# A change to a kernel

A Trainium2 kernel in Tile. Each change is traced through the code before it is run; then its result is given, and at the end why.

## The inputs

From the reference program:

~~~python
kernel_name = 'mk_conv_seq_d2_conv_nchw384_93e2cc'
def setup_inputs(seed: int = 0):
    np.random.seed(seed)
    _w = jnp.asarray
    def _rec_inputs():
        import jax
        import jax.numpy as jnp
        _gk = jax.random.key(seed)
        x = 7.572e-06 + 1 * jax.random.normal(jax.random.fold_in(_gk, 1), (32, 384, 28, 28), jnp.float32)
        return x
    x = _rec_inputs()
    def _L0_conv_setup():
        import jax, jax.numpy as jnp
        import numpy as np
        C = 384
        H = 4 * C
        EPS_LN = 1e-06
        EPS_GRN = 1e-06
        key = jax.random.key(seed)
        ks = jax.random.split(key, 8)
        x = jax.random.normal(ks[0], (32, C, 28, 28), dtype=jnp.float32)
        dw_w = jax.random.normal(ks[1], (C, 1, 7, 7), dtype=jnp.float32) * 0.02
        dw_b = jnp.zeros((C,), dtype=jnp.float32)
        ln_g = jnp.ones((C,), dtype=jnp.float32)
        ln_b = jnp.zeros((C,), dtype=jnp.float32)
        w1 = jax.random.normal(ks[2], (C, H), dtype=jnp.float32) * 0.02
        b1 = jnp.zeros((H,), dtype=jnp.float32)
        grn_g = jnp.zeros((H,), dtype=jnp.float32)
        grn_b = jnp.zeros((H,), dtype=jnp.float32)
        w2 = jax.random.normal(ks[3], (H, C), dtype=jnp.float32) * 0.02
        b2 = jnp.zeros((C,), dtype=jnp.float32)
        return {'x': x, 'dw_w': dw_w, 'dw_b': dw_b, 'ln_g': ln_g, 'ln_b': ln_b, 'w1': w1, 'b1': b1, 'grn_g': grn_g, 'grn_b': grn_b, 'w2': w2, 'b2': b2}
    _L0_conv_all = _L0_conv_setup()
    _L0_conv_in = {k: v for k, v in _L0_conv_all.items() if k in ('dw_w', 'dw_b', 'ln_g', 'ln_b', 'w1', 'b1', 'grn_g', 'grn_b', 'w2', 'b2', )}
    del _L0_conv_all
    def _L1_conv_setup():
        import jax, jax.numpy as jnp
        import numpy as np
        B, C, H, W_SP = (32, 384, 64, 64)
        R = 8
        STD = 0.02
        key = jax.random.key(seed)
        ks = jax.random.split(key, 6)
        return {'x': jax.random.normal(ks[0], (B, C, H, W_SP), dtype=jnp.float32), 'W1': jax.random.normal(ks[1], (R, C), dtype=jnp.float32) * STD, 'W2_1': jax.random.normal(ks[2], (R, C // R), dtype=jnp.float32) * STD, 'W2_2': jax.random.normal(ks[3], (R,), dtype=jnp.float32) * STD, 'W3': jax.random.normal(ks[4], (R, C), dtype=jnp.float32) * STD, 'Wfc': jax.random.normal(ks[5], (C, 3 * R), dtype=jnp.float32) * STD}
    _L1_conv_all = _L1_conv_setup()
    _L1_conv_in = {k: v for k, v in _L1_conv_all.items() if k in ('W1', 'W2_1', 'W2_2', 'W3', 'Wfc', )}
    del _L1_conv_all
    return {
        "x": x,
        "L0_conv_dw_w": _L0_conv_in["dw_w"],
        "L0_conv_dw_b": _L0_conv_in["dw_b"],
        "L0_conv_ln_g": _L0_conv_in["ln_g"],
        "L0_conv_ln_b": _L0_conv_in["ln_b"],
        "L0_conv_w1": _L0_conv_in["w1"],
        "L0_conv_b1": _L0_conv_in["b1"],
        "L0_conv_grn_g": _L0_conv_in["grn_g"],
        "L0_conv_grn_b": _L0_conv_in["grn_b"],
        "L0_conv_w2": _L0_conv_in["w2"],
        "L0_conv_b2": _L0_conv_in["b2"],
        "L1_conv_W1": _L1_conv_in["W1"],
        "L1_conv_W2_1": _L1_conv_in["W2_1"],
        "L1_conv_W2_2": _L1_conv_in["W2_2"],
        "L1_conv_W3": _L1_conv_in["W3"],
        "L1_conv_Wfc": _L1_conv_in["Wfc"],
    }
~~~

## The kernel

This version passes the check below. Parts that the changes do not touch are left out, as marked.

~~~python
from contextlib import ExitStack
import concourse.bass as bass
import concourse.tile as tile
from concourse import mybir
from concourse.masks import make_identity
from concourse._compat import with_exitstack
F32 = mybir.dt.float32
AF = mybir.ActivationFunctionType
ALU = mybir.AluOpType
AX = mybir.AxisListType
P = 128
C = 384
CB = C // P
FF = 4 * C
FB = FF // P
HW = 28
NT = HW * HW
NH = NT // 2
RH = HW // 2
R = 8
EPS = 1e-6
RW = 4
NJ = HW // RW
PW = P // RW
XC = 32
TC = 8
YC = 16
NB = P // XC
REACH = 3 * PW
MW = P + 2 * REACH
T0 = P - REACH
# ... lines 32 to 38 stand in the diff
    ("r", None, "q", "2b", ALU.subtract),
    ("s", None, "r", "2a", ALU.subtract),
    ("t", None, "0b", "q", ALU.add),
    ("u", None, "t", "0a", ALU.add),
    ("v", None, "u", "2a", ALU.subtract),
    ("w", "1b", "0b", "1b", ALU.add),
    ("x", "0a", "v", "w", ALU.subtract),
    ("z", "0b", "v", "2b", ALU.subtract),
)
UPSTEPS = (
    ("p", "+20-21", "B", 1, (("B", "copy", "2b"),)),
    ("s", "-02", "C", 1, (("C", "copy", "0a"),)),
    ("x", "+20", "A", 1, (("A", "copy", "2a"),)),
# ... lines 52 to 64 left out
NS = len(UPSTEPS)
# ... lines 66 to 150 left out
NQ4 = NT // 4
SLOTS = 15
UD = 2
TURNED = 10
UG = 5
def terms(text):
    return [
        (1 if text[i] == "+" else -1, int(text[i + 1]), text[i + 2])
        for i in range(0, len(text), 3)
    ]
@with_exitstack
def convnext_gate_kernel(
# ... lines 163 to 167 left out
    w1: bass.AP,
    fvec: bass.AP,
    w2: bass.AP,
    aw: bass.AP,
    w22: bass.AP,
    wfcT: bass.AP,
    out: bass.AP,
):
    nc = tc.nc
    B = x.shape[0]
    N = NJ * B
    const = ctx.enter_context(tc.tile_pool(name="const", bufs=1))
    dram = ctx.enter_context(tc.tile_pool(name="dram", bufs=1, space=bass.MemoryType.DRAM))
# ... lines 181 to 196 stand in the diff
    gate = const.tile([P, NQ, R], F32, name="gate")
    fct = const.tile([P, CB, NQ, R], F32, name="fct")
    eps_t = const.tile([P, 1], F32, name="eps_t")
    nc.gpsimd.memset(eps_t, EPS)
    yip = ctx.enter_context(tc.tile_pool(name="yip", bufs=1))
    yis = {}
    ws = const.tile([P, CB * FF], F32, name="ws")
    NU1 = 6
    u1_tiles = []
    def load_u1(t, i):
        n = len(u1_tiles) % NU1
        w = ws[:, n * UG * P : (n + 1) * UG * P].rearrange("p (g c) -> p g c", c=P)
        nc.sync.dma_start(w, u1d[t, :, i : i + UG, :])
        u1_tiles.append(w)
        return w
    first_u1 = {}
    NA = len(FORMS) - 1
# ... lines 214 to 263 stand in the diff
            f"{k}{'ab'[h]}": acc[:, k, h * NH : (h + 1) * NH] for k in range(CB) for h in range(2)
        }
        ns = len(FORMS) - 1
        if b == 1:
            n = -(-ns * NH // (KD * NQ4))
            reserved.extend(slots[SLOTS - n :])
            del slots[SLOTS - n :]
            aft = d_room[:, (SLOTS - n) * KD * NQ4 :]
            af = [aft[:, n * NH : (n + 1) * NH] for n in range(ns)]
        else:
            af = [room_af[:, n, :] for n in range(ns)]
        n = 0
        for name, place, in0, in1, op in FORMS:
            if place and name == "w":
                d = o[place]
            else:
                d = af[n]
                n += 1
            tc.keep_in_program_order(eng.tensor_tensor(d, o[in0], o[in1], op))
            o[name] = d
    with ExitStack() as one:
        tp = one.enter_context(tc.tile_pool(name="tp", bufs=1))
        xtp = one.enter_context(tc.tile_pool(name="xtp", bufs=2))
        ufp = one.enter_context(tc.tile_pool(name="ufp", bufs=3))
# ... lines 288 to 295 stand in the diff
            n = 1
            for d in shape:
                n *= d
            t = scr[:parts, nscr : nscr + n]
            nscr += n
            if len(shape) == 1:
                return t
            names = "abc"[: len(shape)]
            return t.rearrange(
                f"p ({' '.join(names)}) -> p {' '.join(names)}", **dict(zip(names, shape))
            )
        dww = scratch([CB, 49])
        nc.sync.dma_start(dww, dw_w.rearrange("(cb p) t -> p cb t", p=P))
        tab = ws[:, : CB * FL].rearrange("p (cb m) -> p cb m", m=FL)
        dwb = tp.tile([P, C], F32, name="dwb")
# ... lines 311 to 328 left out
        NK = C // TC
        def load_t(s, parts=1):
            base = fs[s * TC // P]
            n = TC // parts
            for i in range(parts):
                nc.sync.dma_start(
                    tmat[s % NT2][:, i * n : (i + 1) * n, :].rearrange("p c m -> p (c m)"),
                    bass.AP(
                        tensor=base.tensor,
                        offset=base.offset + (s * TC % P + i * n) * FL,
# ... lines 339 to 341 left out
        NPAD = 3
        xpad = [tp.tile([P, HW, PW], F32, name=f"xpad_{i}") for i in range(NPAD)]
        for t in xpad:
            nc.gpsimd.memset(t[:, :, HW:], 0.0)
        NX = C // XC
# ... lines 347 to 352 stand in the diff
            k, g = divmod(i, NG)
            n = i % NXI
            t = xis[i] = xi_last if n == NXI - 1 else room[:, n * NT : (n + 1) * NT]
            base = x[g * NB, k * XC : k * XC + 1, :]
            nc.sync.dma_start(
                t,
                bass.AP(
                    tensor=base.tensor,
                    offset=base.offset,
                    ap=[[NT, XC], [C * NT, NB], [1, NT]],
                ),
            )
        def pad_x(i):
            dst = xpad[i % NPAD][:, :, :HW]
# ... lines 367 to 372 left out
        def turn_x(i, h, xt, eng=nc.vector):
            g = i % NG
            xv = xt.rearrange("p c (j b) -> p j c b", j=NJ)
            j0, j1 = 4 * h, min(NJ, 4 * h + 4)
            pt = psx.tile([P, 4, P], F32, tag="pt", name=f"pt_{i}_{h}")
            for j in range(j0, j1):
                keep(
                    nc.tensor.transpose(
                        pt[:, j - j0, :],
                        xpad[i % NPAD][:, j * RW : (j + 1) * RW, :].rearrange("p r w -> p (r w)"),
                        ident,
                    )
                )
            dst = xv[:, j0:j1, :, g * NB : (g + 1) * NB]
            src = pt[:, : j1 - j0, :].rearrange("p j (c q) -> p j c q", q=NB)
            if eng is nc.vector:
                eng.tensor_copy(dst, src)
            else:
# ... lines 391 to 399 stand in the diff
            nc.vector.tensor_scalar(gate[:, :CB, :], awt[:, 0], 1.0 / NT, None, ALU.mult)
            nc.vector.tensor_copy(gate[:, 2 * CB :, :], awt[:, 1])
            for cb in range(CB):
                nc.vector.tensor_scalar(
                    grp[:, cb, :], w22b, w21_t[:, cb : cb + 1], None, ALU.mult
                )
            G = C // R
            nc.gpsimd.affine_select(
                out=grp_a, in_=grp, pattern=[[P, CB], [-G, R]], compare_op=ALU.is_ge,
                fill=0.0, base=0, channel_multiplier=1,
            )
            nc.gpsimd.affine_select(
                out=gate[:, CB : 2 * CB, :], in_=grp_a, pattern=[[-P, CB], [G, R]],
                compare_op=ALU.is_ge, fill=0.0, base=G - 1, channel_multiplier=-1,
            )
            pf = psx.tile([P, 4, P], F32, tag="pt", name="pf").rearrange("p a b -> p (a b)")
            for cb in range(CB):
                nc.tensor.transpose(
                    pf[:, cb * 3 * R : (cb + 1) * 3 * R], wfc[:, cb * P : (cb + 1) * P],
                    ident[: 3 * R, : 3 * R],
                )
            for v in range(3):
                q0, nq = v * CB, CB
                nc.vector.tensor_copy(
                    fct[:, :, q0 : q0 + nq, :],
                    pf[:, : CB * 3 * R]
                    .rearrange("p (cb v r) -> p cb v r", cb=CB, v=3)[:, :, v, :]
                    .unsqueeze(2)
                    .to_broadcast([P, CB, nq, R]),
# ... lines 429 to 441 stand in the diff
                pad_x(i)
                if i + AHEAD < GT:
                    load_x(i + AHEAD)
        for i in range(AHEAD):
            load_x(i)
        xt = new_xt(0)
        for i in range(NG):
            pad_x(i)
            if i == 0:
                load_t(0, 2)
                nc.sync.dma_start(dwb, cvec[0:1, :].broadcast_to([P, C]))
            if i == NG - 2:
                for cb in range(CB):
# ... lines 455 to 460 left out
            if i + AHEAD < GT:
                load_x(i + AHEAD)
            for h in range(2):
# ... lines 464 to 470 stand in the diff
            U2 - 3: (
# ... lines 472 to 479 stand in the diff
            9: (wfc, wfcT),
# ... lines 481 to 493 stand in the diff
                    po = pc[:, ci, :N]
                    xc = xt[:, s % SK * TC + c, :]
# ... lines 496 to 502 stand in the diff
                keep(nc.tensor.matmul(po, t[:, c, P : 2 * P], xc, start=True, stop=False))
                keep(
                    nc.tensor.matmul(lo, t[:, c, 2 * P : T0 + MW], after, start=False, stop=False)
# ... lines 506 to 541 stand in the diff
            plan[n * (STEPS_K - 2) // (2 * NG)].append(n)
        def spread(k, q, xn):
            for n in plan[q]:
                g, h = divmod(n, 2)
                i = k * NG + g
# ... lines 547 to 583 stand in the diff
                if s == 0:
                    for i in range(2, 4):
                        nc.gpsimd.tensor_copy(tmat[i][:, 0, :1], xpad[i % NPAD][:, 0, :1])
                        if i == 2:
                            load_t(i)
                load_t(s + 3)
# ... lines 590 to 645 stand in the diff
            i = s - U1
            if 0 <= i < NS:
                form_w(f"u1_{i}", w1v, UPSTEPS[i][1], u1d[:, :, i, :].rearrange("t p c -> p t c"))
            for i in range(ND):
                if s != U2 + i * (NK - 2 - U2) // ND:
                    continue
                form_w(
                    f"u2_{i}", w2v, STEPS[i][1],
                    u2d[i // UD].rearrange("p (u t c) -> p u t c", u=UD, c=P)[:, i % UD],
                )
    up2 = ctx.enter_context(tc.tile_pool(name="up2", bufs=1))
# ... lines 657 to 664 stand in the diff
    dp = ctx.enter_context(tc.tile_pool(name="dp", bufs=1))
    d_room = dp.tile([P, SLOTS * KD * NQ4], F32, name="d_room")
    all_slots = [
        d_room[:, i * KD * NQ4 : (i + 1) * KD * NQ4].rearrange("p (t n) -> p t n", n=NQ4)
# ... lines 669 to 671 left out
    psz = ctx.enter_context(tc.tile_pool(name="psz", bufs=8, space=bass.MemoryType.PSUM))
    def bank(name):
        return psz.tile([P, 512], F32, tag="pz", name=name)
# ... lines 675 to 709 stand in the diff
        junk = junkp.tile([P, NT], F32, tag="junk", name=f"junk_{b}_{f}")
        nc.scalar.activation(junk, ys[b][:, f, :], AF.Square, accum_out=ssqs[b][:, f : f + 1])
    def up(b, hooks):
        o = feats.pop(b)
        ym = ys[b] = yp.tile([P, FB, NT], F32, tag="y", name=f"y_{b}")
        wts, banks, zs = {}, {}, {}
        for t2 in range(0, KT, 2):
            for i, (opnd, _, bk, first, acts) in enumerate(UPSTEPS):
                for t in (t2, t2 + 1):
                    if i % UG == 0:
                        wts[t] = first_u1.pop((t, i), None) or load_u1(t, i)
# ... lines 721 to 765 left out
    def scale(b, f, eng=nc.scalar):
        y = ys[b][:, f, :]
        affine(eng, y, y, gscs[b][:, f : f + 1], gb_t[:, f : f + 1])
        scaled[b, f % 4] = scaled.get((b, f % 4), 0) + 1
    scaled, USES, last_spare = {}, {}, []
    for name in [x for d in SUMS for x in (d[1], d[3])] + [step[0] for step in STEPS]:
        USES[name] = USES.get(name, 0) + 1
    def sums(b):
        if b not in ops:
            yv = ys[b].rearrange("p (t k) n -> p t k n", k=4)
            o = {
                f"{k}{'abcd'[q]}": (yv[:, :, k, q * NQ4 : (q + 1) * NQ4], False)
                for k in range(4)
                for q in range(4)
            }
            spare = last_spare if b >= B - 2 else []
# ... lines 782 to 789 stand in the diff
                    more[:, i * n : (i + 1) * n].rearrange("p (t n) -> p t n", n=NQ4)
                    for i in range(more.shape[1] // n)
                ]
            ops[b] = o, dict(USES), spare, list(SUMS)
        o, uses, spare, todo = ops[b]
        while todo:
            name, a, sign, c = todo[0]
            if any(x[0] != "s" and scaled.get((b, int(x[0])), 0) < KD for x in (a, c)):
                return
            if slots:
                d = slots.pop(0), True
            elif spare:
# ... lines 802 to 817 left out
    def used(b, name):
        o, uses, spare, _ = ops[b]
# ... lines 820 to 823 left out
    def down(b, hooks):
        xt = x_tiles.pop(b)
        sums(b)
        o, _, _, todo = ops[b]
        st = smp.tile([P, NQ], F32, tag="st", name=f"st_{b}")
        stq = smp.tile([P, 3, CB, 4], F32, tag="stq", name=f"stq_{b}")
        left, acc_left = {}, {}
# ... lines 831 to 836 left out
        for i, (opnd, _, bk, reads) in enumerate(STEPS):
# ... lines 838 to 841 left out
            first = bk not in banks
            if first:
                banks[bk] = bank(f"pz_{b}_{bk}")
            pz = banks[bk]
            for t in range(KD):
                nc.tensor.matmul(
                    pz[:, :NQ4],
                    wt[:, i % UD, t, :],
                    o[opnd][0][:, t, :],
                    start=(first and t == 0),
                    stop=(t == KD - 1),
                    skip_group_check=True,
                )
# ... lines 855 to 879 stand in the diff
        gates[b] = xt, st
    def gate_store(b):
        xt, st = gates.pop(b)
        ov = out[b].rearrange("(cb p) n -> p cb n", p=P)
        n = NQ * R
        zt = smp.tile([P, NQ, R], F32, tag="zt", name=f"zt_{b}", bufs=1)
        nc.gpsimd.tensor_tensor(zt, gate, st.unsqueeze(2).to_broadcast([P, NQ, R]), ALU.mult)
        pa = bank(f"pa_{b}")
# ... lines 888 to 890 left out
        lt = smp.tile([P, CB, n], F32, tag="lt", name=f"lt_{b}", bufs=1)
# ... lines 892 to 897 left out
        for cb in range(CB):
# ... lines 899 to 905 left out
    HF = FB // 2
    V, A = nc.vector, nc.scalar
    order = [4 * t + k for k in SCALED for t in range(KD)]
    def adder():
        hooks = {}
        def at(step, fn, *args):
            hooks.setdefault(step, []).append(lambda: fn(*args))
# ... lines 913 to 915 left out
    def within(b):
        hooks, at = adder()
# ... lines 918 to 932 stand in the diff
        elif b == 1:
# ... lines 934 to 946 stand in the diff
            at((2, 0), sums, p)
            at((2, 12), sums, p)
        else:
            for i, f in enumerate(order[HF:]):
                at((0, 5 + 2 * i), scale, p, f)
            for i in range(0, 13, 6):
                at((0, 4 + i), sums, p)
        if b != 1:
            for m in range(HF):
                at((2, 2 + 4 * m), gelu, b, m)
            for m in range(squared(b)):
# ... lines 958 to 970 stand in the diff
        n = b + 1
        last = n == B - 1
# ... lines 973 to 985 stand in the diff
            for f in range(g0, FB):
                at(part((f - g0) // 3), gelu, n, f)
            s0 = squared(n)
            for f in range(s0, FB):
                at(part((1 if last else 3) + (f - s0) // 2), square, n, f)
        if n < B:
            at(part(4 if last else 9), grn, n)
        if b >= 1 and not last:
            at(part(11) if n < B else ND - 8, gate_store, b - 1)
        if n < B:
            at(part(11) if b else 0, load_x, n)
        if last:
            for i, f in enumerate(order):
                at(part(4 + i // 3), scale, n, f, V if i % 3 == 2 else A)
            for i in range(part(7), ND):
                at(i, sums, n)
            if b >= 1:
                at(part(9), gate_store, b - 1)
        elif n < B:
# ... lines 1005 to 1010 stand in the diff
        up(1, within(1))
        slots += reserved
# ... lines 1013 to 1017 left out
def kernel(**inputs):
# ... lines 1019 to 1024 left out
    B = x.shape[0]
# ... lines 1026 to 1041 left out
    args = [
        nc.dram_tensor(k, v.shape, mybir.dt.from_np(v.dtype), kind="ExternalInput").ap()
        for k, v in arrays.items()
    ]
    args.append(nc.dram_tensor("out_0", (B, C, NT), F32, kind="ExternalOutput").ap())
# ... lines 1047 to 1050 left out
~~~

## The check

Each version is built for the chip and then run in the instruction-level simulator with its race detector on. The run must end, and the outputs must be finite and agree with the reference within bounds. A version can fail by a data race, a semaphore race, a deadlock, NaN or inf, wrong values, a read of memory that it has not written, or a refusal by the build. The simulator fills memory that was never written with NaN and refuses most reads of bytes that still belong to an earlier tile. Tile gives a tile its slot at its first write; tiles of one tag take their slots in the order in which the code first writes them, while other ready work may be reordered; a deadlock over slots is found when the kernel is built. The race detector takes semaphore waits and drains, with what follows from them, as order. Queue order serves between TensorE's matmuls and transposes, except in the row-tile case below; on another engine it does not order a compute instruction's write after an earlier compute instruction's read, whatever the distance. It also counts as data races, when nothing orders them, two engines on one PSUM bank and 32-partition quadrant, reads included; two matmuls from different row tiles of one tiling mode into one bank and quadrant; and two Pool instructions in which different Q7 cores both read or both write the same 16 partitions, the cores being counted from each operand's start partition. A wait on an engine's compute instruction covers its earlier compute instructions. Most reads of SBUF or PSUM bytes last written under another tensor's name are refused, padding included.

## Change 1, to the kernel above

~~~diff
--- before.py
+++ after.py
@@ -32,7 +32,9 @@
 SN = 6 * PW + 7
 S0 = T0 + REACH + P - 1 - 3 * PW - 3
 FL = S0 + SN
-NLAST = XC // YC
+YR = NJ * PW
+SQ = 4
+NQD = P // PW
 FORMS = (
     ("p", None, "2b", "1b", ALU.subtract),
     ("q", None, "1a", "1b", ALU.add),
@@ -181,16 +183,17 @@
     smp = ctx.enter_context(tc.tile_pool(name="smp", bufs=3))
     fs = [dram.tile([P + 1, FL], F32, name=f"fs_{cb}") for cb in range(CB)]
     NY = C // YC
-    yd = dram.tile([P, NY - NLAST, B, NJ * YC], F32, name="yd")
+    yd = dram.tile([P, C, YR], F32, name="yd")
+    rsd = [dram.tile([P, YR], F32, name=f"rsd_{i}") for i in range(2)]
     u1d = dram.tile([KT, P, NS, P], F32, name="u1d")
     u2d = dram.tile([ND // UD, P, UD * KD * P], F32, name="u2d")
-    yl = dram.tile([P, NLAST, B, NJ * YC], F32, name="yl")
     ident = const.tile([P, P], F32, name="ident")
     make_identity(nc, ident)
     cv = const.tile([P, 5, CB], F32, name="cv")
-    _, lng_t, lnb_t, b2_t, w21_t = (cv[:, i, :] for i in range(5))
+    dwb_t, lng_t, lnb_t, b2_t, w21_t = (cv[:, i, :] for i in range(5))
     fv = const.tile([P, 3, FB], F32, name="fv")
     b1_t, gg_t, gb_t = (fv[:, i, :] for i in range(3))
+    b1f = const.tile([P, FB], F32, name="b1f")
     ones_f = const.tile([P, P], F32, name="ones_f")
     nc.gpsimd.memset(ones_f, 1.0)
     NQ = 3 * CB
@@ -214,50 +217,47 @@
     room = const.tile([P, CB * NT + NA * NH], F32, name="room")
     room_acc = room[:, : CB * NT].rearrange("p (k n) -> p k n", k=CB)
     room_af = room[:, CB * NT :].rearrange("p (i n) -> p i n", n=NH)
-    x_tiles, yts, sts, accs, pts, feats = {}, {}, {}, {}, {}, {}
-    ssqs, gscs, gates, ys, ops, yns = {}, {}, {}, {}, {}, {}
-    bss = {}
+    x_tiles, accs, feats, rbs = {}, {}, {}, {}
+    ssqs, gscs, gates, ys, ops = {}, {}, {}, {}, {}
     last_u2 = []
+    B0 = min(B, 16)
     def load_y(b):
-        yi = yis[b] = yip.tile([P, NY, NJ, YC], F32, tag="yi", name=f"yi_{b}")
-        yk = yi.rearrange("p k j c -> p k (j c)")
+        yi = yis[b] = yip.tile([P, CB, NQD, YR], F32, tag="yi", name=f"yi_{b}")
+        rb = rbs[b] = rbp.tile([P, NQD, YR], F32, tag="rb", name=f"rb_{b}")
         with tc.issue_after(last_u2[-1]) if last_u2 else ExitStack():
-            nc.sync.dma_start(yk[:, : NY - NLAST], yd[:, :, b, :])
-        nc.sync.dma_start(yk[:, NY - NLAST :], yl[:, :, b, :])
-    def stats(b):
-        mv = sts[b] = smp.tile([P, NJ, 2], F32, tag="mv", name=f"mv_{b}")
-        if b == 0:
-            bs = bss[0].rearrange("p j i v -> p j (i v)")
-        else:
-            bs = bss.pop(b)
-        for j in range(NJ):
-            nc.vector.bn_aggr(mv[:, j, :], bs[:, j, :])
-    def block_stats(b, j):
-        if j == 0:
-            bss[b] = smp.tile([P, NJ, 6], F32, tag="bs", name=f"bs_{b}", bufs=2)
-        nc.vector.bn_stats(bss[b][:, j, :], yis[b][:, :, j, :])
-    def std(b):
-        mv = sts[b]
-        sd = smp.tile([P, NJ], F32, tag="sd", name=f"sd_{b}")
-        nc.scalar.activation(sd, mv[:, :, 1], AF.Sqrt, bias=eps_t, scale=1.0)
-        rstd = smp.tile([P, NJ], F32, tag="rstd", name=f"rstd_{b}")
-        nc.vector.reciprocal(rstd, sd)
-        nmr = smp.tile([P, NJ], F32, tag="nmr", name=f"nmr_{b}")
-        nc.vector.scalar_tensor_tensor(nmr, mv[:, :, 0], -1.0, rstd, ALU.mult, ALU.mult)
-        sts[b] = rstd, nmr
+            for cb in range(CB):
+                load_y_part(b, yi, cb, 0, P)
+        base = rsd[0 if b < B0 else 1]
+        nc.sync.dma_start(
+            rb,
+            bass.AP(
+                tensor=base.tensor,
+                offset=base.offset + b * YR,
+                ap=[[0, P], [B * YR, NQD], [1, YR]],
+            ),
+        )
+    def load_y_part(b, yi, cb, p0, p1):
+        nc.sync.dma_start(
+            yi[p0:p1, cb],
+            yd.rearrange("(q b) c n -> b c q n", b=B)[b, cb * P + p0 : cb * P + p1],
+        )
+    def rows(v):
+        return v.rearrange("p q (j w) -> p (q j) w", w=PW)[:, :, ::-1][:, :, :HW]
+    def normed(b, cbs=range(CB)):
+        if b not in accs:
+            accs[b] = (
+                xp.tile([P, CB, NT], F32, tag="x", name=f"acc_{b}") if b == 1 else room_acc
+            )
+        for cb in cbs:
+            nc.vector.scalar_tensor_tensor(
+                accs[b][:, cb].rearrange("p (r w) -> p r w", w=HW), rows(yis[b][:, cb]),
+                dwb_t[:, cb : cb + 1], rows(rbs[b]), ALU.add, ALU.mult,
+            )
     def affine(eng, out, in_, mul, add):
         if eng is nc.vector:
             eng.tensor_scalar(out, in_, mul, add, ALU.mult, ALU.add)
         else:
             eng.activation(out, in_, AF.Identity, bias=add, scale=mul)
-    def untwist(eng, acc, cb, j0, j1, pt):
-        affine(
-            eng,
-            acc[:, cb, j0 * RW * HW : j1 * RW * HW].rearrange("p (r w) -> p r w", w=HW),
-            pt[:, : j1 - j0, ::-1].rearrange("p j (r w) -> p j r w", w=PW)[:, :, :, :HW],
-            lng_t[:, cb : cb + 1],
-            lnb_t[:, cb : cb + 1],
-        )
     def forms_up(b, eng=nc.gpsimd):
         acc = accs.pop(b)
         o = feats[b] = {
@@ -288,8 +288,9 @@
         ycp = one.enter_context(tc.tile_pool(name="ycp", bufs=2))
         psx = one.enter_context(tc.tile_pool(name="psx", bufs=3, space=bass.MemoryType.PSUM))
         psc = one.enter_context(tc.tile_pool(name="psc", bufs=4, space=bass.MemoryType.PSUM))
-        scr = yip.tile([P, NY, NJ, YC], F32, tag="yi", name="scr")
-        scr = scr.rearrange("p k j c -> p (k j c)")
+        sqp = one.enter_context(tc.tile_pool(name="sqp", bufs=2))
+        scr = yip.tile([P, CB, NQD, YR], F32, tag="yi", name="scr")
+        scr = scr.rearrange("p k q n -> p (k q n)")
         nscr = 0
         def scratch(shape, parts=P):
             nonlocal nscr
@@ -347,6 +348,10 @@
         NG = B // NB
         NXI = 8
         xi_last = tp.tile([P, NT], F32, name="xi_last")
+        ssum = tp.tile([P, SQ, YR], F32, name="ssum")
+        dws = tp.tile([P, 1], F32, name="dws")
+        less = tp.tile([P, P], F32, name="less")
+        nc.vector.memset(less, -1.0 / C)
         GT = NX * NG
         xis = {}
         def load_x(i):
@@ -391,9 +396,10 @@
                 eng.activation(dst, src, AF.Identity)
         def new_xt(k):
             return xtp.tile([P, XC, N], F32, tag="xt", name=f"xt_{k}")
+        w1r = ws.rearrange("p (k f) -> p k f", f=FF)
         w1v = ws.rearrange("p (k t m c) -> p t k m c", t=KT, m=3, c=P)
         w2v = ws.rearrange("p (t k m c) -> p t k m c", t=KD, k=4, c=P)
-        U1, U2 = 4, 22
+        U1, U2 = 6, 24
         stores = []
         SG = 20
         def gate_weights():
@@ -429,13 +435,43 @@
                 )
         def form_w(name, wv, text, dst):
             t = ufp.tile([P, KT, P], F32, tag="uf", name=name)[:, : wv.shape[1], :]
-            for n, (sg, m, k) in enumerate(terms(text)):
-                blk = wv[:, :, int(k), m, :]
-                if n == 0:
-                    nc.gpsimd.tensor_scalar(t, blk, float(sg), None, ALU.mult)
-                else:
-                    nc.gpsimd.tensor_tensor(t, t, blk, ALU.add if sg > 0 else ALU.subtract)
+            todo = sorted(terms(text), key=lambda x: -x[0])
+            blks = [(sg, wv[:, :, int(k), m, :]) for sg, m, k in todo]
+            if len(blks) > 1 and blks[0][0] > 0:
+                (_, a), (sg, c) = blks[:2]
+                nc.gpsimd.tensor_tensor(t, a, c, ALU.add if sg > 0 else ALU.subtract)
+                del blks[:2]
+            else:
+                nc.gpsimd.tensor_scalar(t, blks[0][1], float(blks[0][0]), None, ALU.mult)
+                del blks[:1]
+            for sg, blk in blks:
+                nc.gpsimd.tensor_tensor(t, t, blk, ALU.add if sg > 0 else ALU.subtract)
             stores.append((dst, t))
+        def center_w(part):
+            if part == 0:
+                pb = psx.tile([P, 4, P], F32, tag="pt", name="pb").rearrange("p a b -> p (a b)")
+                for f in range(FB):
+                    for cb in range(CB):
+                        nc.tensor.matmul(
+                            pb[:, f : f + 1], w1r[:, cb, f * P : (f + 1) * P],
+                            lnb_t[:, cb : cb + 1], start=(cb == 0), stop=(cb == CB - 1),
+                        )
+                nc.vector.tensor_tensor(b1f, pb[:, :FB], b1_t, ALU.add)
+                for cb in range(CB):
+                    nc.vector.tensor_scalar(
+                        w1r[:, cb], w1r[:, cb], lng_t[:, cb : cb + 1], None, ALU.mult
+                    )
+                return
+            f0 = (part - 1) * 4 * P
+            pm = psx.tile([P, 4, P], F32, tag="pt", name=f"pm_{part}")
+            pm = pm.rearrange("p a b -> p (a b)")
+            for cb in range(CB):
+                nc.tensor.matmul(
+                    pm, less, w1r[:, cb, f0 : f0 + 4 * P], start=(cb == 0), stop=(cb == CB - 1)
+                )
+            for cb in range(CB):
+                w = w1r[:, cb, f0 : f0 + 4 * P]
+                nc.vector.tensor_tensor(w, w, pm, ALU.add)
         AHEAD = NG
         def pad_next(i):
             if i < GT:
@@ -464,7 +500,7 @@
                 turn_x(i, h, xt, (nc.vector, nc.scalar)[h])
         pad_next(NG)
         later = {
-            2: (
+            3: (
                 ws.rearrange("p (cb f) -> p cb f", f=FF),
                 w1.rearrange("(cb p) f -> p cb f", p=P),
             ),
@@ -472,8 +508,8 @@
                 ws.rearrange("p (fb c) -> p fb c", c=C),
                 w2.rearrange("(fb p) c -> p fb c", p=P),
             ),
-            4: (fv, fvec.rearrange("v (fb p) -> p v fb", p=P)),
-            5: (cv, cvec.rearrange("v (cb p) -> p v cb", p=P)),
+            1: (fv, fvec.rearrange("v (fb p) -> p v fb", p=P)),
+            2: (cv, cvec.rearrange("v (cb p) -> p v cb", p=P)),
             6: (awt[:, 0], aw[0].rearrange("(cb p) r -> p cb r", p=P)),
             7: (awt[:, 1], aw[1].rearrange("(cb p) r -> p cb r", p=P)),
             8: (w22b, w22.broadcast_to([P, R])),
@@ -481,13 +517,16 @@
         }
         SK = XC // TC
         PAIRS = TC // 2
-        B0 = min(B, 16)
-        def conv(s, c2, yc, xt, b0, b1):
+        def conv(s, c2, yt, xt, b0, b1):
             t = tmat[s % NT2]
             nb = b1 - b0
             if not nb:
                 return
-            pc = psc.tile([P, 2, 256], F32, tag="pc", name=f"pc_{s}_{c2}_{b0}")
+            if nb == B:
+                pc = psc.tile([P, 2, 256], F32, tag="pc", name=f"pc_{s}_{c2}_{b0}")
+            else:
+                pc = pcs.pop(0)
+                pcs.append(pc)
             for ci in range(2):
                 c = 2 * c2 + ci
                 if nb == B:
@@ -496,7 +535,7 @@
                     after, before = xc[:, B:], xc[:, : N - B]
                     lo, hi = po[:REACH, : N - B], po[:, B:]
                 else:
-                    po = pc[:, ci, : NJ * nb].rearrange("p (j b) -> p j b", b=nb)
+                    po = pc[:, ci, :N].rearrange("p (j b) -> p j b", b=B)[:, :, b0:b1]
                     xc = xt[:, s % SK * TC + c, :].rearrange("p (j b) -> p j b", b=B)[:, :, b0:b1]
                     after, before = xc[:, 1:], xc[:, : NJ - 1]
                     lo, hi = po[:REACH, : NJ - 1], po[:, 1:]
@@ -506,36 +545,54 @@
                 )
                 keep(nc.tensor.matmul(hi, t[:, c, :P], before, start=False, stop=True))
             cc = s * TC + 2 * c2
-            cy = cc % YC
-            if c2 % 2:
-                nc.vector.tensor_tensor(
-                    yc[:, b0:b1, :, cy : cy + 2].rearrange("p b j c -> p c j b"),
-                    pc[:, :, : NJ * nb].rearrange("p c (j b) -> p c j b", j=NJ),
-                    dwb[:, cc : cc + 2].unsqueeze(2).unsqueeze(3).to_broadcast([P, 2, NJ, nb]),
-                    ALU.add,
-                )
-            else:
-                for ci in range(2):
-                    nc.scalar.activation(
-                        yc[:, b0:b1, :, cy + ci].rearrange("p b j -> p j b"),
-                        pc[:, ci, : NJ * nb].rearrange("p (j b) -> p j b", j=NJ),
-                        AF.Identity,
-                        bias=dwb[:, cc + ci : cc + ci + 1],
-                        scale=1.0,
+            cy = 2 * c2
+            nc.vector.transpose(yt[:, cy : cy + 2, :], pc[:, :, :N])
+            nonlocal sq
+            if cy % SQ == 0:
+                sq = sqp.tile([P, SQ, YR], F32, tag="sq", name=f"sq_{cc}_{b0}")
+            for ci in range(2):
+                nc.scalar.activation(
+                    sq[:, cy % SQ + ci, :], yt[:, cy + ci, :], AF.Square,
+                    bias=dwb[:, cc + ci : cc + ci + 1], scale=1.0,
+                )
+            if cy % SQ == SQ - 2:
+                if cc < SQ:
+                    nc.gpsimd.tensor_copy(ssum, sq)
+                elif b1 < B:
+                    nc.gpsimd.tensor_tensor(
+                        late["s2"], ssum if s == NK - 2 and cy < SQ else late["s2"], sq, ALU.add
                     )
-        def store(yc, kt, b0, b1):
-            yv = yc.rearrange("p b j c -> p b (j c)")
-            if kt < NY - NLAST:
-                nc.sync.dma_start(yd[:, kt], yv)
-                return
-            i = kt - (NY - NLAST)
-            if b0 == 0:
-                for j in range(NJ):
-                    nc.vector.bn_stats(bss[0][:, j, 2 + i, :], yc[:, 0, j, :])
-                nc.vector.tensor_copy(yis[0][:, kt], yc[:, 0])
-            (nc.sync if b1 < B or i + 1 < NLAST else nc.scalar).dma_start(
-                yl[:, i, b0:b1], yv[:, b0:b1]
+                else:
+                    nc.gpsimd.tensor_tensor(ssum, ssum, sq, ALU.add)
+        sq = None
+        def sums_y(dst, yt, n0, n1):
+            nc.vector.tensor_reduce(
+                dst, yt[:, n0:n1, :].rearrange("p c n -> p n c"), AX.X, ALU.add
             )
+        def new_yt(name):
+            return ycp.tile([P, TC + 1, YR], F32, tag="yc", name=name)
+        late, pcs = {}, []
+        def late_tiles():
+            t = new_xt(NX).rearrange("p c n -> p (c n)")
+            n = 0
+            for name, c in (
+                ("yb0", TC + 1), ("yb1", TC + 1), ("s2", SQ), *((f"t{i}", 1) for i in range(10))
+            ):
+                late[name] = t[:, n * YR : (n + c) * YR].rearrange("p (c n) -> p c n", n=YR)
+                n += c
+        def finish(yt, part, s2, half):
+            s1, s2r, mu, va = (late[f"t{1 + 5 * half + i}"][:, 0] for i in range(4))
+            sums_y(s1, yt, TC - SQ, TC + 1)
+            nc.vector.tensor_reduce(s2r, s2.rearrange("p c n -> p n c"), AX.X, ALU.add)
+            nc.vector.scalar_tensor_tensor(mu, s1, dws, part, ALU.add, ALU.add)
+            nc.vector.scalar_tensor_tensor(s1, mu, 1.0 / C**2, mu, ALU.mult, ALU.mult)
+            nc.vector.scalar_tensor_tensor(va, s2r, 1.0 / C, s1, ALU.mult, ALU.subtract)
+            nc.vector.tensor_scalar(va, va, 0.0, EPS, ALU.max, ALU.add)
+            nc.scalar.activation(s2r, va, AF.Sqrt)
+            rs = s1
+            nc.vector.reciprocal(rs, s2r)
+            nc.scalar.dma_start(rsd[half], rs)
+            return rs
         STEPS_K = SK * PAIRS
         plan = [[] for _ in range(STEPS_K)]
         for n in range(2 * NG):
@@ -547,37 +604,36 @@
                 if h == 0:
                     pad_next(i + 1)
                 turn_x(i, h, xn)
-        def first_image(n):
-            V, A = nc.vector, nc.scalar
-            if n == 0:
-                stats(0)
-                std(0)
-            elif n == 1:
-                rstd, nmr = sts[0]
-                for j in range(NJ):
-                    affine(
-                        (V, A)[j % 2], yn0[:, j, :].rearrange("p (k c) -> p k c", c=YC),
-                        yis[0][:, :, j, :], rstd[:, j : j + 1], nmr[:, j : j + 1],
+        def first_image(n, yt):
+            if n == 1:
+                firsts["rs"] = finish(yt, firsts["part"], late["s2"], 0)
+            elif n == 2 * PAIRS:
+                rs = firsts["rs"]
+                pr = [
+                    psx.tile([P, 4, P], F32, tag="pt", name=f"pr_{i}").rearrange(
+                        "p a b -> p (a b)"
+                    )[:, : 2 * YR].rearrange("p (q n) -> p q n", n=YR)
+                    for i in range(2)
+                ]
+                for q in range(NQD):
+                    nc.tensor.matmul(
+                        pr[q // 2][:, q % 2], ident[:, q * B : q * B + 1].to_broadcast([P, P]),
+                        rs, start=True, stop=True,
                     )
-                if B > 1:
-                    load_y(1)
-            elif n in (2, 3):
-                h = n - 2
-                j0, j1 = 4 * h, min(NJ, 4 * h + 4)
-                if h == 0:
-                    accs[0] = room_acc
-                py = [
-                    psx.tile([P, 4, P], F32, tag="pt", name=f"py_0_{h}_{cb}") for cb in range(CB)
-                ]
-                for j in range(j0, j1):
-                    for cb in range(CB):
-                        nc.tensor.transpose(
-                            py[cb][:, j - j0, :], yn0[:, j, cb * P : (cb + 1) * P], ident
+                accs[0] = room_acc
+                for cb in (1, 2, 0):
+                    for i in range(2):
+                        nc.vector.scalar_tensor_tensor(
+                            room_acc[:, cb, i * NH : (i + 1) * NH].rearrange(
+                                "p (r w) -> p r w", w=HW
+                            ),
+                            rows(yis[0][:, cb, 2 * i : 2 * i + 2]),
+                            dwb_t[:, cb : cb + 1], rows(pr[i]), ALU.add, ALU.mult,
                         )
-                for cb in range(CB):
-                    untwist((A, V, A)[cb], room_acc, cb, j0, j1, py[cb])
-                if h:
-                    forms_up(0, V)
+                forms_up(0, nc.vector)
+        firsts = {}
+        yt = new_yt("yt_0")
+        nc.vector.memset(yt[:, TC, :], 0.0)
         for s in range(NK):
             k, si = divmod(s, SK)
             if s + 3 < NK:
@@ -590,56 +646,81 @@
             if s in later:
                 dst, src = later[s]
                 first = dst[:, :1] if len(dst.shape) == 2 else dst[:, 0, :1]
-                nc.gpsimd.tensor_copy(first, yc[: dst.shape[0], 0, 0, :1])
+                nc.gpsimd.tensor_copy(first, yt[: dst.shape[0], TC, :1])
                 nc.sync.dma_start(dst, src)
             if si == 0:
                 xn = new_xt(k + 1) if k + 1 < NX else None
-            if s % 2 == 0:
-                kt = s // 2
-                yc = ycp.tile([P, B, NJ, YC], F32, tag="yc", name=f"yc_{kt}")
             if s == NK - 2:
                 warm = smp.tile([P, 1], F32, tag="warm", name="warm", bufs=1)
                 nc.scalar.activation(warm, eps_t, AF.Sqrt)
-            if s >= NK - 2:
-                if s == NK - 1:
+                late_tiles()
+            if s == NK - 1:
+                y2 = yt, new_yt("yt_a1")
+                for i in range(4):
+                    pcs.append(psc.tile([P, 2, 256], F32, tag="pc", name=f"pc_half_{i}"))
+                    for ci in range(2):
+                        nc.vector.memset(
+                            pcs[i][:, ci, :N].rearrange("p (j b) -> p j b", b=B)[:, :, B0:], 0.0
+                        )
+                nc.vector.tensor_copy(late["yb0"][:, TC, :], yt[:, TC, :])
+                for half, (b0, b1) in enumerate(((0, B0), (B0, B))):
+                    if b0 == b1:
+                        continue
+                    if half:
+                        y2 = late["yb0"], late["yb1"]
+                        for i in range(0, NS, UG):
+                            for t in range(2):
+                                first_u1[t, i] = load_u1(t, i)
                     for n in range(2 * PAIRS):
-                        conv(NK - 2 + n // PAIRS, n % PAIRS, yc, xt, 0, B0)
-                    store(yc, kt, 0, B0)
-                    for i in range(0, NS, UG):
-                        for t in range(2):
-                            first_u1[t, i] = load_u1(t, i)
-                    for n in range(2 * PAIRS):
-                        conv(NK - 2 + n // PAIRS, n % PAIRS, yc, xt, B0, B)
-                        first_image(n)
-                    if B0 < B:
-                        store(yc, kt, B0, B)
-            else:
+                        i, c2 = divmod(n, PAIRS)
+                        conv(NK - 2 + i, c2, y2[i], xt, b0, b1)
+                        if c2 == PAIRS - 1:
+                            for q in range(NQD):
+                                (nc.sync, nc.scalar)[q % 2].dma_start(
+                                    yd[
+                                        q * B + b0 : q * B + b1,
+                                        (NK - 2 + i) * TC : (NK - 1 + i) * TC, :,
+                                    ],
+                                    y2[i][q * B + b0 : q * B + b1, :TC, :],
+                                )
+                            if i == 0:
+                                sums_y(y2[1][:, TC, :], y2[0], 0, TC + 1)
+                        if i and c2 == PAIRS - 3:
+                            part = late[f"t{5 * half}"][:, 0]
+                            sums_y(part, y2[1], 0, TC - SQ)
+                            if not half:
+                                firsts["part"] = part
+                        if half:
+                            first_image(n, firsts["y"])
+                    if not half:
+                        firsts["y"] = y2[1]
+                        load_y_part(0, yis[0], CB - 1, P - 2 * TC, P)
+                first_image(2 * PAIRS, firsts["y"])
+                if B0 < B:
+                    finish(y2[1], part, ssum, 1)
+            elif s < NK - 2:
                 for c2 in range(PAIRS):
-                    conv(s, c2, yc, xt, 0, B)
+                    conv(s, c2, yt, xt, 0, B)
                     if k + 1 < NX:
                         spread(k + 1, si * PAIRS + c2, xn)
-                if s % 2:
-                    store(yc, kt, 0, B)
-                    for h, (k0, k1) in enumerate(((0, NY - NLAST - 4), (NY - NLAST - 4, NY - NLAST))):
-                        if kt != k1 - 1:
-                            continue
-                        if h == 0:
-                            yi = yis[0] = yip.tile([P, NY, NJ, YC], F32, tag="yi", name="yi_0")
-                            bs0 = bss[0] = smp.tile(
-                                [P, NJ, 2 + NLAST, 6], F32, tag="bs0", name="bs0", bufs=1
-                            )
-                        nc.sync.dma_start(
-                            yi[:, k0:k1].rearrange("p k j c -> p k (j c)"), yd[:, k0:k1, 0, :]
-                        )
-                        for j in range(NJ):
-                            nc.vector.bn_stats(bs0[:, j, h, :], yi[:, k0:k1, j, :])
+                nc.sync.dma_start(yd[:, s * TC : (s + 1) * TC, :], yt[:, :TC, :])
+                yn = new_yt(f"yt_{s + 1}")
+                sums_y(yn[:, TC, :], yt, 0, TC + 1)
+                yt = yn
+                if s == 35:
+                    yi = yis[0] = yip.tile([P, CB, NQD, YR], F32, tag="yi", name="yi_0")
+                    for cb in range(2):
+                        load_y_part(0, yi, cb, 0, P)
+                if s == NK - 3:
+                    load_y_part(0, yis[0], CB - 1, 0, P - 2 * TC)
             if si == SK - 1:
                 xt = xn
-                if k + 2 == NX:
-                    yn0 = new_xt(NX).rearrange("p c n -> p (c n)")[:, : NJ * C]
-                    yn0 = yn0.rearrange("p (j c) -> p j c", c=C)
             if s == SG:
                 gate_weights()
+                nc.vector.tensor_reduce(dws, dwb, AX.X, ALU.add)
+            if U1 - 2 <= s < U1:
+                for part in ((0, 1), (2, 3))[s - U1 + 2]:
+                    center_w(part)
             for dst, u in stores:
                 nc.sync.dma_start(dst, u)
             stores.clear()
@@ -657,8 +738,8 @@
     NU2 = 5
     u2_tiles = [up2.tile([P, UD * KD * P], F32, name=f"u2_{i}") for i in range(NU2 - 1)]
     u2_tiles.append(ws[:, NU1 * UG * P :])
+    rbp = ctx.enter_context(tc.tile_pool(name="rbp", bufs=1))
     tep = ctx.enter_context(tc.tile_pool(name="tep", bufs=2))
-    ynp = ctx.enter_context(tc.tile_pool(name="ynp", bufs=3))
     junkp = ctx.enter_context(tc.tile_pool(name="junkp", bufs=1))
     yp = ctx.enter_context(tc.tile_pool(name="yp", bufs=2))
     xp = ctx.enter_context(tc.tile_pool(name="xp", bufs=2))
@@ -675,35 +756,12 @@
     def load_x(b):
         xt = x_tiles[b] = xp.tile([P, CB, NT], F32, tag="x", name=f"x_{b}")
         nc.sync.dma_start(xt, x[b].rearrange("(cb p) n -> p cb n", p=P))
-    def norm(b, j, eng=nc.scalar):
-        rstd, nmr = sts[b]
-        yn = yns[b, j] = ynp.tile([P, C], F32, tag="yn", name=f"yn_{b}_{j}")
-        affine(
-            eng, yn.rearrange("p (k c) -> p k c", c=YC), yis[b][:, :, j, :],
-            rstd[:, j : j + 1], nmr[:, j : j + 1],
-        )
-    def turn(b, j):
-        yn = yns.pop((b, j))
-        h = j // 4
-        if j == 0:
-            accs[b] = (
-                xp.tile([P, CB, NT], F32, tag="x", name=f"acc_{b}") if b == 1 else room_acc
-            )
-        if j % 4 == 0:
-            pts[b] = [
-                bank(f"py_{b}_{h}_{cb}").rearrange("p (j q) -> p j q", q=P) for cb in range(CB)
-            ]
-        for cb in range(CB):
-            nc.tensor.transpose(pts[b][cb][:, j % 4, :], yn[:, cb * P : (cb + 1) * P], ident)
-    def evac(b, h):
-        for cb in range(CB):
-            untwist(nc.scalar, accs[b], cb, 4 * h, min(NJ, 4 * h + 4), pts[b][cb])
     def run(hooks, key):
         for fn in hooks.get(key, ()):
             fn()
     def gelu(b, f):
         y = ys[b][:, f, :]
-        nc.scalar.activation(y, y, AF.Gelu, bias=b1_t[:, f : f + 1], scale=1.0)
+        nc.scalar.activation(y, y, AF.Gelu, bias=b1f[:, f : f + 1], scale=1.0)
     def square(b, f):
         if f == 0:
             ssqs[b] = smp.tile([P, FB], F32, tag="ssq", name=f"ssq_{b}")
@@ -782,8 +840,8 @@
             if b >= max(1, B - 2):
                 n = KD * NQ4
                 if b == B - 2:
-                    more = yip.tile([P, NY, NJ, YC], F32, tag="yi", name="more")
-                    more = more.rearrange("p k j c -> p (k j c)")
+                    more = yip.tile([P, CB, NQD, YR], F32, tag="yi", name="more")
+                    more = more.rearrange("p k q n -> p (k q n)")
                 else:
                     more = room
                 spare += [
@@ -855,25 +913,32 @@
             used(b, opnd)
             for sg, m, hn in terms(reads):
                 h = "abcd".index(hn)
-                xh = xt[:, m, h * NQ4 : (h + 1) * NQ4]
+                xh = xt[:, m, :].rearrange("p (j q w) -> p q j w", q=NQD, w=HW)[:, NQD - 1 - h]
+                pzh = pz[:, :NQ4].rearrange("p (j w) -> p j w", w=HW)
                 op = ALU.add if sg > 0 else ALU.subtract
                 left[m, hn] -= 1
                 if left[m, hn]:
-                    nc.vector.tensor_tensor(xh, xh, pz[:, :NQ4], op)
+                    nc.vector.tensor_tensor(xh, xh, pzh, op)
                     continue
                 nc.vector.scalar_tensor_tensor(
-                    xh, xh, b2_t[:, m : m + 1], pz[:, :NQ4], ALU.add, op,
+                    xh, xh, b2_t[:, m : m + 1], pzh, ALU.add, op,
                     accum_out=stq[:, 0, m, h : h + 1],
                 )
-                for v, op2 in ((1, ALU.max), (2, ALU.min)):
-                    nc.vector.tensor_reduce(stq[:, v, m, h : h + 1], xh, AX.X, op2)
+                if b == B - 1:
+                    for v, op2 in ((1, ALU.max), (2, ALU.min)):
+                        nc.vector.tensor_reduce(stq[:, v, m, h : h + 1], xh, AX.XY, op2)
+                elif not any(left[m, x] for x in "abcd"):
+                    for v, op2 in ((1, ALU.max), (2, ALU.min)):
+                        nc.vector.tensor_reduce(
+                            st[:, v * CB + m : v * CB + m + 1], xt[:, m, :], AX.X, op2
+                        )
             sums(b)
             if pending and not todo and i > TURNED:
                 run(hooks, "after sums")
                 pending = False
             run(hooks, i)
         assert not pending
-        for v, op2 in enumerate((ALU.add, ALU.max, ALU.min)):
+        for v, op2 in enumerate((ALU.add, ALU.max, ALU.min)[: 3 if b == B - 1 else 1]):
             nc.vector.tensor_reduce(st[:, v * CB : (v + 1) * CB], stq[:, v], AX.X, op2)
         ys.pop(b)
         ops.pop(b)
@@ -918,15 +983,7 @@
         p = b - 1
         if b == 0:
             if B > 1:
-                for j in range(NJ):
-                    at((0, 12), block_stats, 1, j)
-                at((0, 12), stats, 1)
-                at((0, 12), std, 1)
-                for j in range(NJ):
-                    at((0, 18 + 2 * (j // 2)), norm, 1, j, V)
-                    at((0, 18 + 2 * (j // 2)), turn, 1, j)
-                    if j in (3, NJ - 1):
-                        at((0, 18 + 2 * (j // 2)), evac, 1, j // 4)
+                at((0, 18), normed, 1)
                 at((0, 24), forms_up, 1)
             if B > 2:
                 at((2, 0), load_y, 2)
@@ -934,13 +991,7 @@
             for m in range(HF):
                 at((0, 2 + 2 * m), gelu, p, HF + m)
                 at((0, 14 + m), square, p, HF + m)
-            if B > 2:
-                for j in range(NJ):
-                    at((0, 8), block_stats, 2, j)
-                at((0, 8), stats, 2)
             at((0, 20), grn, p)
-            if B > 2:
-                at((0, 29), std, 2)
             for i, f in enumerate(order):
                 at((0, 22) if i < 6 else (2, 0), scale, p, f, V if i % 3 else A)
             at((0, 23), sums, p)
@@ -958,13 +1009,6 @@
                 at((2, 28 if m >= HF // 2 else 22 + 2 * m), square, b, m)
         if 2 <= b and b + 1 < B:
             at((0, 0), load_y, b + 1)
-            for j in range(NJ):
-                at((0, 20 + j), block_stats, b + 1, j)
-            at((0, 28), stats, b + 1)
-            at((0, 28), std, b + 1)
-        if 1 <= b and b + 1 < B:
-            for j in range(3):
-                at((2, 24 + 2 * j), norm, b + 1, j)
         return hooks
     def beside(b):
         hooks, at = adder()
@@ -973,13 +1017,8 @@
         def part(i):
             return i * ND // 15
         if b + 2 < B:
-            for i, jj in ((0, (0, 1)), (3, (2, 3)), (7, (4, 5)), (TURNED, (6,))):
-                for j in jj:
-                    at(i, turn, b + 2, j)
-                for j in {0: (3, 4), 3: (5, 6)}.get(i, ()):
-                    at(i, norm, b + 2, j)
-                if i in (3, TURNED):
-                    at(i, evac, b + 2, i // TURNED)
+            for cb in range(CB):
+                at(2 + 3 * cb, normed, b + 2, (cb,))
             at("after sums", forms_up, b + 2)
         if n < B:
             g0 = 0 if n == 1 else HF
@@ -1005,6 +1044,8 @@
             for i, f in enumerate(order[:HF]):
                 at(part(9) + 1 + i, scale, n, f)
         return hooks
+    if B > 1:
+        load_y(1)
     up(0, within(0))
     load_x(0)
     if B > 1:
~~~

### Trace

1. Hunks in the diff's order.
- Constants: `YR` = 7·32 = 224, `SQ` = 4, `NQD` = 4, with `N` = 224, `NK` = 48, `SK` = 4, `PAIRS` = 4.
- DRAM: `yd` becomes [128, 384, 224], `rsd[0..1]` are new, `yl` goes. `dwb_t` and `b1f` are new.
- `load_y`, `load_y_part`, `rows`, `normed`: tag `yi` is [P,3,4,224], tag `rb` is [P,4,224].
- Phase one gains `sqp`, `ssum`, `dws`, `less` and `w1r`. `U1, U2` become 6, 24.
- `form_w` is reordered. `center_w` adds `pb` and `pm_*` on tag `pt`.
- `later`: w1 moves to s=3, `fv` to 1, `cv` to 2.
- `conv`: `pcs` rotation, `nc.vector.transpose`, Square, Pool sums. `finish`, `late_tiles` and `first_image` are new or rewritten.
- Main loop: `yt` tiles on tag `yc`, the two halves at s=47, `center_w` at s=4 and 5.
- Phase two: `rbp` replaces `ynp`, `gelu` reads `b1f`, `down` views `xh` by quarter, hooks change, `load_y(1)` moves.

2. `nc.vector.transpose(yt[:, cy : cy + 2, :], pc[:, :, :N])`. The Trainium skill, VectorE: DVE Perf Modes, states that this transposes 32×32 blocks only; 128 and 224 both divide by 32. Input partition 32q+i, column 32j+b lands at partition 32q+b, column 32j+i. That matches `yd.rearrange("(q b) c n -> b c q n", b=B)`. The source is PSUM, one tensor input, which VectorE may read. Whether the builder accepts a PSUM source for this instruction the Trainium skill does not say; this stays open.

3. Row order. The removed `untwist` reversed all 128 partitions, so old partition p = 127 − (32r + w) gives q = 3 − r, i = 31 − w. `rows` reverses only within 32, so w is restored and `acc` row (q j) is image row 4j + 3 − q. Token quarter h is therefore q = h. In `down`, `xh` takes index `NQD - 1 - h` of `(j q w)`, image row 4j + 3 − h. The two agree, and GRN sums are indifferent to token order. The pad columns i = 0..3 are cut by `[:, :, :HW]`. They hold finite convolution values, so `rsd` is finite there, with `max(va, 0) + EPS` guarding the root.

4. Statistics. Slot `TC` of `yt_0` is zeroed, then `sums_y(yn[:, TC, :], yt, 0, TC + 1)` carries the running sum. At s=45, `yt_46` gets the total of channels 0..367. In half 0, `sums_y(y2[1][:, TC, :], y2[0], 0, 9)` adds chunk 46. `part` sums slots 0..3 of chunk 47 at c2=1, after both pairs are written. `finish` sums slots 4..8, and `mu = s1 + dws + part` includes the bias total. `va = s2r/C − mu²/C²` uses squares taken with the bias. The mean subtraction moves into `center_w`: `less` = −1/384 summed over three `cb` matmuls subtracts the column mean after the `lng_t` scale. With `ln_g` = 1 this equals LayerNorm followed by w1.

5. Square sums. cc=0, 2: `sq` is filled in slots 0..3, and `cc < SQ` at cc=2 copies it to `ssum`. Middle trips add. Half 0 has `b1 < B`: at s=46, cy=2, `late["s2"] = ssum + sq`; at cy=6 and at s=47 it accumulates into `late["s2"]`. `ssum` stays untouched until half 1, where `b1 == B` adds in place. So `late["s2"]` is right for columns b < 16 and `ssum` for b ≥ 16. `ssum` rows b < 16 double nothing that is read: `load_y` takes `rsd[0]` for b < 16, `rsd[1]` otherwise. All Pool operands start at partition 0 over 128 partitions, so each Q7 core keeps its own 16.

6. Unwritten bytes in `pcs`. Half 0 matmuls write columns b < 16 of each j; the memsets write b ≥ 16; the transpose reads `[:, :, :N]`, all covered. Does `start=True` spoil the zeros? The Trainium skill, PSUM, states that the flag clears bits and leaves data, so the zeros survive. Each ci group opens with its own `start=True` over its columns after the earlier group has finished. In half 1 columns b < 16 hold finite half-0 values. Eight `conv` calls per half rotate four tiles, each [P,2,256] fp32 = one bank, all first written by the memsets after the s=45 tiles have been read. s=46 runs no `conv`, so `bufs=4` suffices.

7. `late_tiles`. The count is 9+9+4+10 = 32 rows of 224 = 7168 = `XC·N`, exact. `finish` uses t1..t4 and t6..t9, `part` t0 and t5. On tag `xt` with `bufs=2`: `xt_11` is live, `xt_10` was last read at s=43, so the slot is free. `yb0` slot `TC` is copied from `yt_46`, which half 0 does not overwrite. `yb1` slot `TC` comes from `sums_y` at i=0. No slot is read unwritten.

8. Tag `yc`, `bufs=2`. `yt_46` and `yt_a1` are live together; `yt_45` is released after its DMA and `sums_y`. `firsts["y"]` = `yt_a1` is read at n=1 of half 1, and no later tile wants the slot.

9. Image 0 loads. At s=35 channels 0..287 are stored, and cb 0, 1 need 0..255. At s=45 channels to 367 are stored, and `load_y_part(…, 0, 112)` needs 256..367. The last 16 channels come after the half-0 stores, whose partitions q·32+0..15 include b=0. `yi_0` needs the slot of `scr`, whose scratch is read up to `gate_weights` at s=20 in the printed lines, before s=35. `load_y(1)` follows all stores and both `rsd` writes; its slot frees after `first_image(8)`.

10. `first_image(8)`. `pr[0]`, `pr[1]` take two of three `pt` banks; 2·224 = 448 ≤ 512. `ident[:, q·32].to_broadcast` copies row q·32 of `rs` to all partitions; all of `rs` is finite, so 0·x stays 0. A zero-step stationary operand is new, and the Trainium skill does not say whether the build takes it. The `scalar_tensor_tensor` has 14×28 views on all three operands and one PSUM input. The reversal after `(q j)` merging is legal since q steps 224 = 7·32.

11. Timing of weights. `fv` (s=1), `cv` (s=2) and w1 (s=3) precede `center_w` at s=4. The `first` copy reads `yt[:, TC, :1]`, always written. `form_w` for u1 runs from s=6 for `NS` steps, and w2 loads at `U2 - 3` = 21; the gap U2−3−U1 = 15 is the same as before, and `UG` = 5 with `NU1` = 6 fits `NS` = 15. `pb` columns are separate groups in sequence, and later `start` flags leave their data. `terms` sorting keeps the sum. `cvec` row 0 is `dw_b`, as the `dwb` load shows.

12. `down`. `st` columns CB..3CB are written per m once all four quarters finish; the last image keeps `stq`. The filling of `left` is in lines left out. Only `stq[:, 0]` is read for earlier images, and it is written by `accum_out`.

13. Space. Phase one: `ycp` grows from 2·14336 to 2·8064, a fall of 12544 bytes; `sqp` adds 7168, `ssum` 3584, `less` 512, so the net is about −1.2 KiB. `yi` stays 10752. Phase two trades `ynp` (4608) for `rb` (3584). Neither phase grows.

14. Weighing. No unwritten read, slot deadlock or wrong sum follows from the printed lines. The remaining risk is a build refusal of the PSUM-source transpose or the broadcast stationary operand, neither shown to be illegal. The riskiest new access is the half-0 transpose over columns no matmul wrote, closed by the `nc.vector.memset(pcs[i]…[:, :, B0:], 0.0)` line. The version is expected to pass.

Verdict before the run: it passes the check (chance of passing: 66 in 100).

### Result

The version passed the check. It also gave the right result on a Trainium2 chip.

## Why change 1 passed

A near version read memory that it had not written, or went out of bounds:

~~~text
RuntimeError: Attempt to read data for psum tensor pc_46_0_0_3947 (id: 382) accessed memory that's potentially conflicting with
  - pc_45_0_0_3884 (line 525, id: 378)
~~~

From that version to this one:

~~~diff
--- before.py
+++ after.py
@@ -523,5 +523,9 @@
             if not nb:
                 return
-            pc = psc.tile([P, 2, 256], F32, tag="pc", name=f"pc_{s}_{c2}_{b0}")
+            if nb == B:
+                pc = psc.tile([P, 2, 256], F32, tag="pc", name=f"pc_{s}_{c2}_{b0}")
+            else:
+                pc = pcs.pop(0)
+                pcs.append(pc)
             for ci in range(2):
                 c = 2 * c2 + ci
@@ -568,5 +572,5 @@
         def new_yt(name):
             return ycp.tile([P, TC + 1, YR], F32, tag="yc", name=name)
-        late = {}
+        late, pcs = {}, []
         def late_tiles():
             t = new_xt(NX).rearrange("p c n -> p (c n)")
@@ -653,4 +657,10 @@
             if s == NK - 1:
                 y2 = yt, new_yt("yt_a1")
+                for i in range(4):
+                    pcs.append(psc.tile([P, 2, 256], F32, tag="pc", name=f"pc_half_{i}"))
+                    for ci in range(2):
+                        nc.vector.memset(
+                            pcs[i][:, ci, :N].rearrange("p (j b) -> p j b", b=B)[:, :, B0:], 0.0
+                        )
                 nc.vector.tensor_copy(late["yb0"][:, TC, :], yt[:, TC, :])
                 for half, (b0, b1) in enumerate(((0, B0), (B0, B))):
~~~

The riskiest place is the split of the last two chunks into halves. There the matmuls write only images `b0:b1` of each j block, 7·16 = 112 of the 224 columns per `ci`. Yet `nc.vector.transpose(yt[:, cy : cy + 2, :], pc[:, :, :N])` reads all 224.

The deciding rule is the check's: most reads of SBUF or PSUM bytes last written under another tensor's name are refused. The near version kept `pc = psc.tile(...)` for every call, so `pc_46_0_0` (s=46, c2=0, b0=0) took a slot whose columns b ≥ 16 it never wrote. With `bufs=4` and four tiles per step, the slot's previous owner is `pc_45_0_0`, the tensor the message names. The message does not name the reading instruction; it is likely the transpose, the only printed reader of `pc`.

In this version `pc = pcs.pop(0)` supplies one of four `pc_half_{i}` tiles. Their `memset` covers `[:, :, B0:]`, and half 0's matmuls cover b < 16, so every column read belongs to that tile. Half 1 reuses the same tiles and finds half-0 values in b < 16.

The zeros survive `start=True`: the Trainium skill, PSUM, states that the flag clears written-bits and leaves data. The chip run, separate from the simulator pass, gave the right result.

The trace in hindsight. Step 6 decided it, and step 14 named the `memset` of `pcs` as the closing line, the access on which the near version failed. Step 13 is false in "`ycp` grows from 2·14336": it shrinks, from 2·14336 to 2·8064 bytes. Step 5 is wrong in "columns b < 16": after the transpose b lies on partitions 32q + b, so `late["s2"]` and `ssum` are right by partition. The result settles both open doubts: the build accepts the PSUM-source `nc.vector.transpose` (step 2) and the broadcast stationary operand (step 10). Step 11 inferred `NS` = 15 from `UG` and `NU1`, with most of `UPSTEPS` left out. Step 3's mapping of quarter h and step 12's `left` also rested on left-out lines.

To carry over. When a change makes matmuls write only part of a PSUM tile while its reader takes the full width, check that the remaining columns are written under that same tile's name before the first read.
